# A change to a kernel

A Trainium2 kernel in Tile. Each change is traced through the code before it is run; then its result is given, and at the end why.

## The inputs

The reference program's inputs, by name, type and shape:

~~~text
x: float32 [8, 256, 512]
ctx_2048: float32 [8, 256, 512]
mask_1x1xSxS2_fc1: float32 [1, 1, 256, 256]
mask_Bx1xSxS2_ff1: float32 [8, 1, 256, 256]
L0_xattn_w_q: float32 [512, 512]
L0_xattn_w_k: float32 [512, 512]
L0_xattn_w_v: float32 [512, 512]
L0_xattn_w_o: float32 [512, 512]
L0_xattn_alpha: float32 []
L1_xattn_Wqkv0: float32 [3072, 256]
L1_xattn_Wqkv1: float32 [3072, 256]
L1_xattn_Winj0: float32 [3072, 256]
L1_xattn_Winj1: float32 [3072, 256]
L1_xattn_Wo: float32 [256, 1024]
L1_xattn_bo: float32 [256]
L1_xattn_r_w_bias: float32 [16, 64]
L2_xattn_ln1_s: float32 [512]
L2_xattn_ln1_b: float32 [512]
L2_xattn_w_qkv: float32 [512, 1536]
L2_xattn_b_qkv: float32 [1536]
L2_xattn_w_ao: float32 [512, 512]
L2_xattn_b_ao: float32 [512]
L2_xattn_ln2_s: float32 [512]
L2_xattn_ln2_b: float32 [512]
L2_xattn_w_q: float32 [512, 512]
L2_xattn_b_q: float32 [512]
L2_xattn_w_kv: float32 [512, 1024]
L2_xattn_b_kv: float32 [1024]
L2_xattn_w_co: float32 [512, 512]
L2_xattn_b_co: float32 [512]
L2_xattn_ln3_s: float32 [512]
L2_xattn_ln3_b: float32 [512]
L2_xattn_w1: float32 [512, 2048]
L2_xattn_b1: float32 [2048]
L2_xattn_w2: float32 [2048, 512]
L2_xattn_b2: float32 [512]
L3_xattn_ln1_w: float32 [512]
L3_xattn_ln1_b: float32 [512]
L3_xattn_ln2_w: float32 [512]
L3_xattn_ln2_b: float32 [512]
L3_xattn_maa_x: float32 [512]
L3_xattn_maa_w1: float32 [512, 160]
L3_xattn_maa_w2: float32 [5, 32, 512]
L3_xattn_maa_stack: float32 [1, 5, 512]
L3_xattn_time_decay: float32 [512]
L3_xattn_td_w1: float32 [512, 64]
L3_xattn_td_w2: float32 [64, 512]
L3_xattn_u: float32 [32, 16, 1]
L3_xattn_Wr: float32 [512, 512]
L3_xattn_Wk: float32 [512, 512]
L3_xattn_Wv: float32 [512, 512]
L3_xattn_Wg: float32 [512, 512]
L3_xattn_Wo: float32 [512, 512]
L3_xattn_gn_w: float32 [512]
L3_xattn_gn_b: float32 [512]
L3_xattn_ffn_maa_k: float32 [512]
L3_xattn_ffn_maa_r: float32 [512]
L3_xattn_Wfk: float32 [512, 512]
L3_xattn_Wfr: float32 [512, 512]
L3_xattn_Wfv: float32 [512, 512]
~~~

## The kernel

This version passes the check below. Parts that the changes do not touch are left out, as marked.

~~~python
import math
from contextlib import ExitStack
from functools import partial
from itertools import chain
import numpy as _np
import concourse.bass as bass
import concourse.tile as tile
from concourse import mybir
from concourse._compat import with_exitstack
from concourse.masks import make_identity
F32 = mybir.dt.float32
F32R = mybir.dt.float32r
# ... lines 13 to 19 left out
H = 512
class K:
# ... lines 22 to 25 left out
    def hi(self, eng, dst, src):
# ... lines 27 to 29 left out
        elif eng == "v":
# ... lines 31 to 33 left out
    def lo(self, eng, dst, src, hi):
        nc = self.nc
        e = nc.vector if eng == "v" else nc.gpsimd
        e.tensor_tensor(dst, src, hi.bitcast(F32), ALU.subtract)
    def split(self, hi, lo, src, e1="a", e2="v"):
        self.hi(e1, hi, src)
        self.lo(e2, lo, src, hi)
# ... lines 41 to 46 left out
def layer0(k, B, ident, xn, xT, cT, wq, wk, wv, woT, alpha, zout):
    tc, nc = k.tc, k.nc
    scale = 1.0 / math.sqrt(H)
    with ExitStack() as ctx:
        wp = ctx.enter_context(tc.tile_pool(name="l0w", bufs=1, reuse_waits="tile"))
# ... lines 52 to 56 left out
        with tc.tile_pool(name="l0s", bufs=2, reuse_waits="tile") as sp:
            for (a, b, dh, dl) in ((wk, wq, MTh, MTl), (wv, woT, WVh, WVl)):
                hl = []
                for nm, src in (("a", a), ("b", b)):
                    f = sp.tile([P, 4, H], F32, tag="wf", name="wf")
                    nc.sync.dma_start(f, src.rearrange("(c p) h -> p c h", p=P))
                    h_ = sp.tile([P, 4, H], F32R, tag="wh" + nm, name="wh")
                    l_ = sp.tile([P, 4, H], F32R, tag="wl" + nm, name="wl")
                    for c in range(4):
                        k.split(h_[:, c], l_[:, c], f[:, c], "a", "v")
                    hl.append((h_, l_))
# ... lines 68 to 72 left out
        ip = ctx.enter_context(tc.tile_pool(name="l0i", bufs=2, reuse_waits="tile"))
        sp = ctx.enter_context(tc.tile_pool(name="l0t", bufs=2, reuse_waits="tile"))
        s2 = ctx.enter_context(tc.tile_pool(name="l0sm", bufs=3, reuse_waits="tile"))
        pp = ctx.enter_context(tc.tile_pool(name="l0p", bufs=2, space=PSUM, reuse_waits="tile"))
        for bp in range(B // 2):
            b0 = 2 * bp
            xc = {}
            for nm, src in (("c", cT), ("x", xT)):
# ... lines 81 to 83 left out
                h_ = ip.tile([P, 4, 2, SH], F32R, tag=nm + "h", name="inh")
                l_ = ip.tile([P, 4, 2, SH], F32R, tag=nm + "l", name="inl")
                for c in range(4):
                    k.split(h_[:, c], l_[:, c], f[:, c], "p", "p")
                xc[nm] = (h_, l_)
# ... lines 89 to 95 left out
            for bb in range(2):
# ... lines 97 to 103 left out
                S = pp.tile([P, 2, SH], F32, tag="S", name="S")
# ... lines 105 to 119 left out
                T = pp.tile([P, 2, SH], F32, tag="T", name="T")
                for st in range(2):
                    for it in range(2):
                        nc.tensor.transpose(T[:, st, it * P:it * P + P], Pm[:, it, st * P:st * P + P], ident)
                Th = s2.tile([P, 2, SH], F32R, name="Th"); Tl = s2.tile([P, 2, SH], F32R, name="Tl")
                k.split(Th, Tl, T)
# ... lines 126 to 134 left out
def layer1(k, B, ident, z, u, w, woT, bo, rwb, zout):
    tc, nc = k.tc, k.nc
    NP = 8
    NU = (B // 2) * NP
    ET = mybir.EngineType
    with ExitStack() as ctx:
# ... lines 141 to 179 left out
        def acts(bp, q):
            d = A[bp]
            f, c = d["f", q], q % 2
            h_ = zp.tile([P, 2, 512], F32R, tag=f"{q}h", name="zh")
            l_ = zp.tile([P, 2, 512], F32R, tag=f"{q}l", name="zl")
            k.split(h_, l_, f, "a", "v" if q % 2 or bp == 0 else "p")
            d[q] = h_, l_
# ... lines 187 to 200 left out
        def gemm(un, t, i, part):
# ... lines 202 to 215 left out
            if i == 0:
                if t == 0:
                    d["X1"], d["X2"] = xp.tile([P, 2, 2, 512], F32R, tag="X1", name="X1"), X2s[un % 2]
                elif t == 1:
# ... lines 220 to 232 left out
            def rest():
# ... lines 234 to 239 left out
                if i == 1:
                    a_, b_ = (d["X2"][0:64], d["X1"][0:64]) if t == 0 else (d["K1"][64:128], d["K1"][0:64])
                    for bb in range(2):
                        k.hi("p", a_[:, bb], b_[:, bb].bitcast(F32))
            posts.append((act, rest if t < 2 else None))
        def turn_v(un, bb):
# ... lines 246 to 250 left out
            posts.append((lambda: nc.scalar.copy(v, ps), None))
# ... lines 252 to 279 left out
        def pv(un, g):
# ... lines 281 to 292 left out
            elif j > 1:
                nc.vector.tensor_tensor(d["Q", bb], d["Q", bb], Pt, ALU.add)
            if j == 3:
                av = d["av", bb] = ap_.tile([P, 512], F32, tag="av", name="av", bufs=3)
                posts.append((lambda: nc.scalar.copy(av, pav), None))
# ... lines 298 to 303 left out
        def sums(un):
# ... lines 305 to 317 left out
            posts.append((spread, None))
# ... lines 319 to 353 left out
        def outproj(un, bb, ot):
# ... lines 355 to 359 left out
            posts.append((lambda: nc.vector.tensor_tensor(acc[:, ot, bb], acc[:, ot, bb], po, ALU.add), None))
        def centre(bp, bb):
# ... lines 362 to 374 left out
            posts.append((None, post))
        def variance(bp, bb):
# ... lines 377 to 383 left out
            posts.append((None, lambda: nc.vector.tensor_copy(d["va"][:, 4 * bb:4 * bb + 4], ps)))
# ... lines 385 to 393 left out
        def normed(bp, bb):
# ... lines 395 to 402 left out
            posts.append((None, post))
# ... lines 404 to 417 left out
        for un in range(-1, NU + 1):
            cur, nxt, prv = 0 <= un < NU, un + 1 < NU, un >= 1
            end, last = un == NU, un == NU - 1
            bp = (un - 2) // NP
            done = un >= 2 and (un - 2) % NP == NP - 1 and not end
            for s in range(16):
# ... lines 424 to 431 left out
                if prv and s == 0:
                    pv(un - 1, 7)
                    posts.pop()[0]()
# ... lines 435 to 459 left out
                if prv and not end:
# ... lines 461 to 465 left out
                    if s in (9, 12):
                        heads(un - 1, s // 12, "av" if last else "ap")
                    if s in (11, 12, 14, 15):
                        outproj(un - 1, s // 14, s % 2 if s > 12 else s - 11)
# ... lines 470 to 476 left out
                if un >= 3 and (un - 3) % NP == NP - 1 and not end and s < 5:
                    if s % 2:
                        spread_dev((un - 3) // NP, s // 2)
                    elif s:
                        normed((un - 3) // NP, s // 4)
                if un + 2 < NU:
                    if s in (4, 10, 14):
                        weights(un + 2, {4: 1, 10: 0, 14: 2}[s])
                    if s in (2, 7):
                        load_w(un + 2, s // 7 * 2)
                if un + 3 < NU and s == 12:
                    load_w(un + 3, 1)
                if cur and s == 3:
                    load_wo(un)
                if un + 2 < NU:
                    if (un + 2) % NP == 0:
                        b1 = (un + 2) // NP
                        if s in (5, 6):
                            raw(b1, s - 5)
                        if s >= 12:
                            acts(b1, s - 12)
                        if s in (12, 13):
                            raw(b1, s - 10)
                if last:
                    if s == 10:
                        sums_now(un, 0)
                    if s == 13:
                        sums_now2(un, 0)
                        wo_split(un)
                if end:
                    bp = NU // NP - 1
                    if s == 0:
                        sums_now(un - 1, 1)
                        heads(un - 1, 0, "av")
                        outproj(un - 1, 0, 0)
                        outproj(un - 1, 0, 1)
                    if s == 1:
                        sums_now2(un - 1, 1)
                        heads(un - 1, 1, "av")
                        centre(bp, 0)
                        outproj(un - 1, 1, 0)
                        outproj(un - 1, 1, 1)
                    if s == 2:
                        variance(bp, 0)
                    if s == 3:
                        centre(bp, 1)
                    if s == 4:
                        variance(bp, 1)
                    if s == 5:
                        deviation(bp)
                        for bb in range(2):
                            spread_dev(bp, bb)
                            normed(bp, bb)
def ln_rows(k, pool, dst, src, n):
    nc = k.nc
    mv = pool.tile([P, n, 2], F32, tag="mv", name="mv")
    for i in range(n):
        st = pool.tile([P, 6], F32, tag="st", name="st")
        nc.vector.bn_stats(st, src[i])
        nc.vector.bn_aggr(mv[:, i], st)
    sd = pool.tile([P, n], F32, tag="sd", name="sd")
    nc.scalar.activation(sd, mv[:, :, 1], AF.Sqrt, bias=k.eps)
    rd = pool.tile([P, n], F32, tag="rd", name="rd")
    nc.vector.reciprocal(rd, sd)
    for i in range(n):
        nc.vector.tensor_scalar(dst[i], src[i], mv[:, i, 0:1], rd[:, i:i + 1], ALU.subtract, ALU.mult)
def attention(k, B, ident, xin, xout, wq, wk, wv, wo, bq, bk, bv, bo, lns, lnb, mask, kvT):
    tc, nc = k.tc, k.nc
    HD = 32
    scale = 1.0 / math.sqrt(HD)
    self_kv = kvT is None
    NB = B // 2
    with ExitStack() as ctx:
        E = ctx.enter_context
        sp = E(tc.tile_pool(name="atp", bufs=4, reuse_waits="tile"))
        ip = E(tc.tile_pool(name="ati", bufs=1, reuse_waits="tile"))
        sm = E(tc.tile_pool(name="atm", bufs=4, reuse_waits="tile"))
        cp = E(tc.tile_pool(name="atc", bufs=1, reuse_waits="tile"))
        hl = E(tc.tile_pool(name="ath", bufs=1, reuse_waits="tile"))
        cp2 = E(tc.tile_pool(name="atd", bufs=1, reuse_waits="tile"))
        qp = E(tc.tile_pool(name="atq", bufs=2, reuse_waits="tile"))
        xp = E(tc.tile_pool(name="atx", bufs=2, reuse_waits="tile"))
        pg = E(tc.tile_pool(name="atg", bufs=2, space=PSUM, reuse_waits="tile"))
# ... lines 560 to 566 stand in the diff
            for bb in range(2):
                nc.sync.dma_start(xi[:, 2 * bb:2 * bb + 2], xin[2 * bp + bb].rearrange("(t p) e -> p t e", p=P))
        def load_mask(b):
            key = b if mask.shape[0] > 1 else 0
            if key not in masks:
                m = xp.tile([P, 2, SH], F32, tag="mk", name="mk", bufs=min(2, mask.shape[0]))
                nc.sync.dma_start(m, mask[key].rearrange("(t p) j -> p t j", p=P))
                masks[key] = [m]
            masks[b] = masks[key]
        def mask_term(b):
            if len(masks[b]) == 1:
                c = xp.tile([P, 2, SH], F32, tag="mc", name="mc", bufs=min(2, mask.shape[0]))
                nc.vector.tensor_scalar(c, masks[b][0], 1.0, 10000.0 / scale, ALU.subtract, ALU.mult)
                masks[b].append(c)
        load_in(0)
        def col(nm, a):
            t = ip.tile([P, 4], F32, name=nm)
            nc.sync.dma_start(t, a)
            return t
        s_, b_ = col("lns", lns), col("lnb", lnb)
        def pre(eng, ins):
            if eng in k.mark:
                tc.add_manual_dep(k.mark[eng], getattr(ins, "ins", ins).name, mybir.DependencyInfo(mybir.DependencyClass.NoSync, mybir.DependencyReason.DATA))
        def weight(nm, src, bias, normed):
            h_, l_ = W[nm] = [(cp2 if nm == "v" else cp).tile([P, 4, H], F32R, name="w" + nm + e) for e in "hl"]
            s3 = src.rearrange("(c p) n -> p c n", p=P)
            B_[nm] = col("b" + nm, bias)
            W["f", nm] = []
            for c0 in (0, 2):
                f = sp.tile([P, 2, H], F32, tag="T", name="wst")
                nc.sync.dma_start(f, s3[:, c0:c0 + 2])
                for c in (c0, c0 + 1):
                    x = f[:, c - c0]
                    W["f", nm].append(x)
                    if normed:
                        ins = nc.scalar.activation(h_[:, c], x, AF.Identity, scale=s_[:, c:c + 1])
                        low = nc.vector.scalar_tensor_tensor(l_[:, c], x, s_[:, c:c + 1], h_[:, c].bitcast(F32), ALU.mult, ALU.subtract)
                    else:
                        ins = nc.scalar.copy(h_[:, c], x)
                        k.lo("p", l_[:, c], x, h_[:, c])
                    if nm != "v":
                        pre("a", ins)
                        if normed:
                            pre("v", low)
        def lift(nm):
            ps = pg.tile([P, 4], F32, tag="g", name="lift")
            for t in range(4):
                for c in range(4):
                    nc.tensor.matmul(ps[:, t:t + 1], W["f", nm][c][:, t * P:t * P + P], b_[:, c:c + 1], start=(c == 0), stop=(c == 3))
            nc.vector.tensor_tensor(B_[nm], B_[nm], ps, ALU.add)
        W, B_ = {}, {}
        W = {}
        def stats(bp, tks):
            d = S[bp]
            if "mv" not in d:
                d["mv"] = sm.tile([P, 4, 2], F32, tag="mv", name="mv", bufs=2)
            for tk in tks:
                st = sm.tile([P, 6], F32, tag="st", name="st")
                for ins in (nc.vector.bn_stats(st, d["xi"][:, tk]), nc.vector.bn_aggr(d["mv"][:, tk], st)):
                    if bp == 0:
                        pre("v", ins)
        def deviation(bp):
            d = S[bp]
            d["sd"] = sm.tile([P, 4], F32, tag="sd", name="sd", bufs=2)
            ins = nc.scalar.activation(d["sd"], d["mv"][:, :, 1], AF.Sqrt, bias=k.eps)
            if bp == 0:
                pre("a2", ins)
        def norm(bp, tks):
            d = S[bp]
            if 0 in tks:
                d["rd"] = sm.tile([P, 4], F32, tag="rd", name="rd", bufs=2)
                nc.vector.reciprocal(d["rd"], d["sd"])
            rd = d["rd"]
            for tk in tks:
                x = d["xi"][:, tk]
                ins = nc.vector.tensor_scalar(x, x, d["mv"][:, tk, 0:1], rd[:, tk:tk + 1], ALU.subtract, ALU.mult)
                if bp == 0:
                    pre("v2", ins)
        def turn(bp, tk):
            d = S[bp]
            if tk == 0:
                d["x"] = [hl.tile([P, 4, 512], F32R, tag=n, name=n) for n in ("xh", "xl")]
                if self_kv:
                    d["kv"] = d["x"]
            ps = pg.tile([P, 4, P], F32, tag="g", name="g")
            sl = slice(tk * P, tk * P + P)
            h_, l_ = d["x"][0][:, :, sl], d["x"][1][:, :, sl]
            def pe():
                for c in range(4):
                    nc.tensor.transpose(ps[:, c], d["xi"][:, tk, c * P:c * P + P], ident)
            if tk % 2:
                L["pe"].append(pe)
# ... lines 659 to 665 stand in the diff
                    nc.tensor.matmul(ps, lh, rh, start=(i == 0), stop=False)
                    nc.tensor.matmul(ps, lh, rl, start=False, stop=False)
                    nc.tensor.matmul(ps, ll, rh, start=False, stop=(i == 3))
            some(0)
            L["pe"].append(lambda: some(2))
        def load_kv(bp, c):
            d = S[bp]
            if c == 0:
                d["kv"] = [xp.tile([P, 4, 2, SH], F32R, tag=n, name=n, bufs=1).rearrange("p c b s -> p c (b s)") for n in ("kh", "kl")]
            f = xp.tile([P, 2, SH], F32, tag="kf", name="kf")
            nc.sync.dma_start(f, kvT[2 * bp:2 * bp + 2, c * P:c * P + P].rearrange("b p s -> p b s"))
            L["pool"].append(lambda: k.split(d["kv"][0][:, c], d["kv"][1][:, c], f.rearrange("p b s -> p (b s)"), "p", "p"))
        def qk(bp, t, nm):
            d = S[bp]
            xh, xl = d["x"] if nm == "q" else d["kv"]
            os_ = slice(t * P, t * P + P)
            ps = pg.tile([P, 2, SH], F32, tag="g", name="g")
            halves(ps, [(W[nm][0][:, c, os_], W[nm][1][:, c, os_], xh[:, c], xl[:, c]) for c in range(4)])
            T = d[nm, t] = qp.tile([96, 4, 2, SH], F32R, tag=nm, name=nm)
            bias = B_[nm]
            r0 = 64 if nm == "q" else 32
            full = [xp.tile([P, 512], F32R, tag=e + "f", name="full") for e in "hl"]
            pv_ = ps.rearrange("p b s -> p (b s)")
            def low():
                nc.vector.scalar_tensor_tensor(full[1], pv_, bias[:, t:t + 1], full[0].bitcast(F32), ALU.add, ALU.subtract)
                for f, r in zip(full, (0, r0)):
                    for h in range(4):
                        nc.sync.dma_start(T[r:r + 32, h].rearrange("p b s -> p (b s)").bitcast(F32), f[32 * h:32 * h + 32].bitcast(F32))
# ... lines 694 to 700 stand in the diff
            ps = pg.tile([P, H], F32, tag="g", name="g")
            halves(ps, [(d["kv"][0][:, c, sl], d["kv"][1][:, c, sl], W["v"][0][:, c], W["v"][1][:, c]) for c in range(4)])
            V = d["v", tk] = xp.tile([P, H], F32, tag="V", name="V", bufs=6)
            L["act"].append(lambda: nc.scalar.copy(V, ps))
        def outproj(bp, tk):
            d = S[bp]
            b, r0 = 2 * bp + tk // 2, tk % 2 * P
            sl = slice(tk * P, tk * P + P)
            ps = pg.tile([P, H], F32, tag="g", name="g")
            def pe(c0):
                for c in (c0, c0 + 1):
                    nc.tensor.matmul(ps, d["av", c][:, sl], W["o"][:, c], start=(c == 0), stop=(c == 3))
            pe(0)
            L["pe"].append(lambda: pe(2))
            xr = d["xr", tk]
            def post():
                nc.vector.tensor_tensor(xr, xr, ps, ALU.add)
                L["store"].append(lambda: nc.scalar.dma_start(xout[b, r0:r0 + P], xr))
            L["dve"].append(post)
        def load_xr(bp, tk):
            b, r0 = 2 * bp + tk // 2, tk % 2 * P
            xr = S[bp]["xr", tk] = xp.tile([P, H], F32, tag="xr", name="xr", bufs=2)
            nc.sync.dma_start(xr, xin[b, r0:r0 + P])
            L["pool"].append(lambda: nc.gpsimd.tensor_tensor(xr, xr, bot, ALU.add))
        def scores(u):
            bp, t, bb, hp = u
            d = S[bp]
            ps = d["S", u] = p_s.tile([P, 2, 2, SH], F32, tag="S", name="S")
            for h2 in range(2):
                for it in range(2):
                    h = 2 * hp + h2
                    nc.tensor.matmul(ps[:, h2, it], d["q", t][:, h, bb, it * P:it * P + P], d["k", t][:, h, bb], start=True, stop=True)
        def soft(u):
            bp, t, bb, hp = u
            d = S[bp]
            m, c = masks[2 * bp + bb]
            T = d["T", u] = sp.tile([P, 2, 2, SH], F32, tag="T", name="T")
            nc.vector.tensor_tensor(T, d["S", u], m.unsqueeze(1).broadcast_to((P, 2, 2, SH)), ALU.mult)
            mx = sm.tile([P, 4], F32, tag="mx", name="mx")
            for i in range(4):
                sl = T[:, i // 2, i % 2]
                nc.vector.tensor_tensor_reduce(sl, sl, c[:, i % 2], 1.0, -3.0e38, ALU.add, ALU.max, mx[:, i:i + 1])
            nb = d["nb", u] = sm.tile([P, 4], F32, tag="nb", name="nb")
            nc.vector.tensor_scalar(nb, mx, -scale, None, ALU.mult)
        def expo(u, rows):
            d = S[u[0]]
            if 0 in rows:
                d["sums", u] = sm.tile([P, 4], F32, tag="sums", name="sums")
            for i in rows:
                sl = d["T", u][:, i // 2, i % 2]
                nc.scalar.activation(sl, sl, AF.Exp, bias=d["nb", u][:, i:i + 1], scale=scale, accum_out=d["sums", u][:, i:i + 1])
        def scale_p(u):
            d = S[u[0]]
            r = sm.tile([P, 4], F32, tag="r", name="r")
            nc.vector.reciprocal(r, d["sums", u])
            for i in range(4):
                sl = d["T", u][:, i // 2, i % 2]
                nc.gpsimd.tensor_scalar(sl, sl, r[:, i:i + 1], 1.0, ALU.mult, ALU.mult)
        def flip(u, h2):
            d = S[u[0]]
            Tp = p_a.tile([P, 2, SH], F32, tag="T", name="Tp")
            for jt in range(2):
                for it in range(2):
                    nc.tensor.transpose(Tp[:, jt, it * P:it * P + P], d["T", u][:, h2, it, jt * P:jt * P + P], ident)
            d["PT", u, h2] = xp.tile([P, 2, SH], F32, tag="PT", name="PT", bufs=5)
            return lambda: nc.scalar.copy(d["PT", u, h2], Tp)
        def pv(u):
            bp, t, bb, hp = u
            if hp == 0:
                return None
            d = S[bp]
            if bb == 0:
                d["av", t] = xp.tile([P, 512], F32, tag="av", name="av", bufs=6)
            pa = p_a.tile([P, SH], F32, tag="av", name="pa")
            for jt in range(2):
                for h in range(4):
                    o = t * P + 32 * h
                    nc.tensor.matmul(pa[32 * h:32 * h + 32], d["v", 2 * bb + jt][:, o:o + 32], d["PT", (bp, t, bb, h // 2), h % 2][:, jt],
                                     start=(jt == 0), stop=(jt == 1), tile_position=(0, 32 * h))
            return lambda: nc.scalar.activation(d["av", t][:, bb * SH:bb * SH + SH], pa, AF.Identity, bias=B_["v"][:, t:t + 1])
        unit = lambda n: (n // 16, n % 16 // 4, n % 4 // 2, n % 2)
        NS = 16 * NB
        pv_copy, dev = None, []
        for n in range(-13, NS + 9):
# ... lines 785 to 790 stand in the diff
            if 4 <= n < NS + 4:
                flip(unit(n - 4), 0)()
            if pv_copy:
                pv_copy()
# ... lines 795 to 801 stand in the diff
                last = bp == NB - 1
                first = bp == 0
                if r == -19:
                    load_in(bp)
                if r == -13 and first:
                    weight("q", wq, bq, True)
                    weight("k", wk, bk, self_kv)
                    for nm in "qk" if self_kv else "q":
                        lift(nm)
                st = (-12, -11) if first else (-15, -14)
                if r in st:
                    stats(bp, (0, 1) if r == st[0] else (2, 3))
                if r == st[1]:
                    dev.append(bp)
                st = (-10, -9, -8, -7) if first else (-13, -11, -9, -7)
                if r in st:
                    norm(bp, (st.index(r),))
                if r == -6 and first:
                    weight("v", wv, bv, self_kv)
                    if self_kv:
                        lift("v")
                    W["o"] = cp2.tile([P, 4, H], F32, name="wot")
                    nc.sync.dma_start(W["o"], wo.rearrange("(c p) n -> p c n", p=P))
                    bot = cp2.tile([P, H], F32, name="bot")
                    nc.sync.dma_start(bot, bo.broadcast_to((P, H)))
                if r in (-1, 1):
                    load_mask(2 * bp + (r + 1) // 2)
                if r in (0, 2):
                    mask_term(2 * bp + r // 2)
                if r in (-6, -5):
                    if not self_kv:
                        load_kv(bp, 2 * r + 12)
                        load_kv(bp, 2 * r + 13)
                    turn(bp, 2 * r + 12)
                    turn(bp, 2 * r + 13)
                if r in (-4, -1, 3, 7):
                    qk(bp, (r + 5) // 4, "q")
                if r in (-3, 1, 5, 9):
# ... lines 840 to 869 stand in the diff
    tc, nc = k.tc, k.nc
    NB = B // 2
    with ExitStack() as ctx:
        E = ctx.enter_context
        cp = E(tc.tile_pool(name="mlc", bufs=1, reuse_waits="tile"))
        st = E(tc.tile_pool(name="mlst", bufs=3, reuse_waits="tile"))
        xp = E(tc.tile_pool(name="mlx", bufs=1, reuse_waits="tile"))
        sm = E(tc.tile_pool(name="mlm", bufs=4, reuse_waits="tile"))
        hp = E(tc.tile_pool(name="mlh", bufs=3, reuse_waits="tile"))
        pg = E(tc.tile_pool(name="mlg", bufs=4, space=PSUM, reuse_waits="tile"))
        p_o = E(tc.tile_pool(name="mlo", bufs=1, space=PSUM, reuse_waits="tile"))
        rows = lambda x, bp: x[2 * bp:2 * bp + 2].rearrange("b (t p) e -> p (b t) e", p=P)
        X, W1, W2, q_ = {}, {}, {}, []
        def load(dst, src):
            if q_:
                with tc.issue_after(q_[-1]):
                    ins = nc.sync.dma_start(dst, src)
            else:
                ins = nc.sync.dma_start(dst, src)
            q_.append(getattr(ins, "ins", ins))
        def load_in(bp):
            X["xi"] = xp.tile([P, 4, H], F32, tag="xi", name="xi")
            load(X["xi"], rows(xin, bp))
        def normed(bp):
            ln_rows(k, sm, [X["xi"][:, tk] for tk in range(4)], [X["xi"][:, tk] for tk in range(4)], 4)
        def turn(bp, tk):
            if tk == 0:
                X[bp] = [xp.tile([P, 4, 512], F32R, tag=n, name=n, bufs=2) for n in ("xh", "xl")]
            ps = pg.tile([P, 4, P], F32, tag="g", name="g")
            for c in range(4):
                nc.tensor.transpose(ps[:, c], X["xi"][:, tk, c * P:c * P + P], ident)
            xa = hp.tile([P, 4, P], F32, tag="gl", name="xa", bufs=2)
            for c in range(4):
                nc.scalar.activation(xa[:, c], ps[:, c], AF.Identity, bias=b_[:, c:c + 1], scale=s_[:, c:c + 1])
            k.split(X[bp][0][:, :, tk * P:tk * P + P], X[bp][1][:, :, tk * P:tk * P + P], xa, "p", "v")
        load_in(0)
        s_ = cp.tile([P, 4], F32, name="s_")
        load(s_, lns)
        b_ = cp.tile([P, 4], F32, name="b_")
        load(b_, lnb)
        b1t = cp.tile([P, 16], F32, name="b1t")
        load(b1t, b1)
        def weight1(q):
            W1[q] = [cp.tile([P, 4, 512], F32R, name=f"w1{e}{q}") for e in "hl"]
            for c0 in (0, 2):
                f = st.tile([P, 2, 512], F32, tag="w", name="wst")
                load(f, w1.rearrange("(c p) n -> p c n", p=P)[:, c0:c0 + 2, q * 512:q * 512 + 512])
                for c in (c0, c0 + 1):
                    k.split(W1[q][0][:, c], W1[q][1][:, c], f[:, c - c0], "a", "v")
        def weight2(f0):
            W2[f0] = [cp.tile([P, 2, H], F32R, name=f"w2{e}{f0}") for e in "hl"]
            f = st.tile([P, 2, 512], F32, tag="w", name="wst")
            load(f, w2.rearrange("(c p) n -> p c n", p=P)[:, 2 * f0:2 * f0 + 2])
            for c in range(2):
                k.split(W2[f0][0][:, c], W2[f0][1][:, c], f[:, c], "a", "p")
        weight1(0)
        normed(0)
        for tk in range(4):
            turn(0, tk)
        b2t = cp.tile([P, H], F32, name="b2t")
        load(b2t, b2.broadcast_to((P, H)))
        for bp in range(NB):
            xh, xl = X[bp]
            po = [p_o.tile([P, H], F32, tag=f"o{tk}", name="po") for tk in range(4)]
            def second(f, hh, hl):
                wh, wl = (w[:, f % 2] for w in W2[f // 2])
                for tk in range(4):
                    sl = slice(tk * P, tk * P + P)
                    for q, (a, b) in enumerate(((hh, wh), (hh, wl), (hl, wh))):
                        nc.tensor.matmul(po[tk], a[:, sl], b, start=(f == 0 and q == 0), stop=(f == 15 and q == 2))
            prev = []
            for f in range(16):
                ps = pg.tile([P, 512], F32, tag="g", name="g")
                fs = slice(f % 4 * P, f % 4 * P + P)
                wh, wl = W1[f // 4]
                k.mm3(ps, [(wh[:, c, fs], wl[:, c, fs], xh[:, c], xl[:, c]) for c in range(4)])
                g = hp.tile([P, 512], F32, tag="gl", name="gl", bufs=2)
                nc.scalar.activation(g, ps, AF.Gelu_apprx_tanh, bias=b1t[:, f:f + 1])
                hh = hp.tile([P, 512], F32R, tag="hh", name="hh")
                hl = hp.tile([P, 512], F32R, tag="hl", name="hl")
                k.split(hh, hl, g, "v", "v")
                prev.append((f, hh, hl))
# ... lines 952 to 955 left out
                if len(prev) > 2:
                    second(*prev.pop(0))
                if bp + 1 < NB:
                    if f == 1:
                        load_in(bp + 1)
                    elif f == 4:
                        normed(bp + 1)
                    elif f in (9, 10, 11, 12):
# ... lines 964 to 980 left out
def layer3a(k, B, ident, xin, gout, oout, st0, s0, w):
    tc, nc = k.tc, k.nc
    with ExitStack() as ctx:
        E = ctx.enter_context
        cp = E(tc.tile_pool(name="tmc", bufs=1, reuse_waits="tile"))
        pg = E(tc.tile_pool(name="tmg", bufs=5, space=PSUM, reuse_waits="tile"))
        def const(nm, a):
            t = cp.tile(list(a.shape), F32, name=nm)
# ... lines 989 to 991 left out
        ap_ = E(tc.tile_pool(name="tma", bufs=2, reuse_waits="tile"))
# ... lines 993 to 1021 left out
        def mix(b, j):
            q, r0 = divmod(32 * j, P)
            rs = slice(r0, r0 + 32)
            (xxh, xxl), out = S[b]["xx"], []
            for c2 in range(2):
                ps = pg.tile([P, 2, SH], F32, tag="g", name="g")
                for e in range(2):
                    cs = slice((2 * c2 + e) * P, (2 * c2 + e) * P + P)
                    for i, (a, b_) in enumerate(((m2h, xxh), (m2h, xxl), (m2l, xxh))):
                        nc.tensor.matmul(ps[:, e], a[rs, q, cs], b_[rs, q], start=(i == 0), stop=(i == 2), tile_position=(r0, 0))
                out.append(ps)
# ... lines 1033 to 1036 left out
                nc.vector.scalar_tensor_tensor(x[:, c], d["ps", j][c // 2][:, c % 2], ms[:, j, c:c + 1], d["sx"][:, c], ALU.add, ALU.mult)
# ... lines 1038 to 1049 left out
        def keep(b, nm, n, j, c2):
            if c2 == 0:
                S[b][nm] = ap_.tile([P, 4, SH], F32, tag=nm, name=nm)
            nc.scalar.copy(S[b][nm][:, 2 * c2:2 * c2 + 2], project(b, n, j, c2))
        def proj(b, r):
# ... lines 1055 to 1059 left out
            elif r == -5:
                xi = d["xi"]
                ln_rows(k, sm, [xi[:, it] for it in range(2)], [xi[:, it] for it in range(2)], 2)
            elif r == -4:
# ... lines 1064 to 1071 left out
            elif r == -3:
# ... lines 1073 to 1080 left out
                for q, (o0, n) in enumerate(((0, 128), (128, 32))):
# ... lines 1082 to 1086 left out
                    d["xt"].append(t)
            elif r == -2:
# ... lines 1089 to 1094 left out
            elif r == -1:
                mixed(b, 2)
            elif r == 0:
                keep(b, "v", "Wv", 2, 0)
                mix(b, 0)
            elif r == 1:
# ... lines 1101 to 1103 left out
                later.append((d["vv"].rearrange("(c p) t -> p c t", p=P), d["v"]))
            elif r == 2:
                keep(b, "k", "Wk", 0, 0)
                mix(b, 3)
            elif r == 3:
# ... lines 1109 to 1111 left out
            elif r == 4:
# ... lines 1113 to 1115 left out
            elif r == 5:
# ... lines 1117 to 1123 left out
            elif r == 6:
# ... lines 1125 to 1134 left out
            if r in (6, 7):
# ... lines 1136 to 1138 left out
                if r == 7:
                    later.append((gout[b].rearrange("(c p) t -> p c t", p=P), d["g"]))
# ... lines 1141 to 1183 left out
        def store(b, c):
# ... lines 1185 to 1192 left out
            if c == 3:
                later.append((oout[b].rearrange("(t p) e -> p t e", p=P), on))
        unit = lambda n: (n // 8, n % 8 // 2, n % 2)
        E(tc.manual_schedule(engines={mybir.EngineType.Pool, mybir.EngineType.DVE, mybir.EngineType.PE}))
        NS = 8 * B
        for n in range(-14, NS + 3):
            if -4 <= n < NS - 4 and n % 2 == 0:
                load_A(*unit(n + 4)[:2])
            if -2 <= n < NS - 2:
                kv(*unit(n + 2))
            while later:
                nc.gpsimd.dma_start(*later.pop(0))
            if 0 < n <= NS:
                reduce(*unit(n - 1))
            if 1 < n <= NS + 1 and n % 2 == 1:
                store(*unit(n - 2)[:2])
            if -1 <= n < NS - 1 and n % 2 == 1:
                bonus(*unit(n + 1)[:2])
# ... lines 1211 to 1214 left out
            if 0 <= n < NS:
                scan(*unit(n))
def layer3b(k, B, ident, xin, gin, oin, xout, st0, w):
    tc, nc = k.tc, k.nc
    NB = B // 2
    with ExitStack() as ctx:
# ... lines 1221 to 1229 left out
        S = {}
# ... lines 1231 to 1242 left out
        def const(nm, a):
            t = cp.tile(list(a.shape), F32, name=nm)
# ... lines 1245 to 1251 left out
        def weight(n):
            h_ = wp.tile([P, 4, H], F32R, name=n + "h")
            l_ = wp.tile([P, 4, H], F32R, name=n + "l")
            for c0 in (0, 2):
                f = xp.tile([P, 2, H], F32, tag="wst", name="wst")
                nc.sync.dma_start(f, rows(n)[:, c0:c0 + 2])
                for c in range(2):
                    k.split(h_[:, c0 + c], l_[:, c0 + c], f[:, c], "a", "p")
                yield
            WR[n] = h_, l_
# ... lines 1262 to 1360 left out
        for bp in range(NB):
# ... lines 1362 to 1366 left out
def tile_kernel(ctx, tc, *aps):
    a = dict(zip(_ORDER, aps))
    B = 8
    nc = tc.nc
    k = K(tc)
    cp = ctx.enter_context(tc.tile_pool(name="const", bufs=1))
# ... lines 1373 to 1392 left out
def _layouts(i):
# ... lines 1394 to 1398 left out
    cols = lambda v: v.reshape(-1, P).T
    row = lambda v: v.reshape(1, -1)
    x, c = g["x"], g["ctx_2048"]
    B = x.shape[0]
    w1 = _np.stack([_np.stack([l1(f"{n}{h}") for n in ("Wqkv", "Winj")]) for h in range(2)])
    w1 = w1.reshape(2, 2, 3, 8, P, 2, P).transpose(3, 6, 2, 0, 1, 5, 4)
    d = {
        "x": x, "ctx": c, "xT": x.transpose(0, 2, 1), "cT": c.transpose(0, 2, 1),
        "l0_wq": l0("w_q"), "l0_wk": l0("w_k"), "l0_wv": l0("w_v"), "l0_woT": l0("w_o").T, "l0_alpha": l0("alpha").reshape(1, 1),
        "l1_w": w1, "l1_woT": l1("Wo").T.reshape(8, P, SH).transpose(1, 0, 2), "l1_bo": l1("bo").reshape(2, P).T, "l1_rwb": l1("r_w_bias").reshape(8, P).T,
# ... lines 1409 to 1420 left out
    for n in ("Wr", "Wk", "Wv", "Wg", "Wo", "Wfk", "Wfr", "Wfv"):
        d[n] = l3(n).T
# ... lines 1423 to 1433 left out
def kernel(**inputs):
# ... lines 1435 to 1440 left out
    _ORDER.clear()
    for name, v in _layouts(inputs).items():
        v = _np.ascontiguousarray(v)
        arrays[f"in_{name}_dram"] = v
        _ORDER.append(name)
        args.append(nc.dram_tensor(f"in_{name}_dram", v.shape, _mybir.dt.from_np(v.dtype), kind="ExternalInput").ap())
    _ORDER.append("out")
    args.append(nc.dram_tensor("out_0_dram", (8, SH, H), F32, kind="ExternalOutput").ap())
# ... lines 1449 to 1452 left out
~~~

## The check

Each version is built for the chip and then run in the instruction-level simulator with its race detector on. The run must end, and the outputs must be finite and agree with the reference within bounds. A version can fail by a data race, a semaphore race, a deadlock, NaN or inf, wrong values, a read of memory that it has not written, or a refusal by the build. The simulator fills memory that was never written with NaN and refuses most reads of bytes that still belong to an earlier tile. Tile gives a tile its slot at its first write; tiles of one tag take their slots in the order in which the code first writes them, while other ready work may be reordered; a deadlock over slots is found when the kernel is built. The race detector takes semaphore waits and drains, with what follows from them, as order. Queue order serves between TensorE's matmuls and transposes, except in the row-tile case below; on another engine it does not order a compute instruction's write after an earlier compute instruction's read, whatever the distance. It also counts as data races, when nothing orders them, two engines on one PSUM bank and 32-partition quadrant, reads included; two matmuls from different row tiles of one tiling mode into one bank and quadrant; and two Pool instructions in which different Q7 cores both read or both write the same 16 partitions, the cores being counted from each operand's start partition. A wait on an engine's compute instruction covers its earlier compute instructions. Most reads of SBUF or PSUM bytes last written under another tensor's name are refused, padding included.

## Change 1, to the kernel above

~~~diff
--- before.py
+++ after.py
@@ -560,7 +560,8 @@
         p_s = E(tc.tile_pool(name="ats", bufs=2, space=PSUM, reuse_waits="tile"))
         p_a = E(tc.tile_pool(name="ata", bufs=1, space=PSUM, reuse_waits="tile"))
         S, masks = {}, {}
-        L = {n: [] for n in ("early", "act", "low", "dve", "pool", "store", "pe")}
+        L = {n: [] for n in ("pe", "early", "act", "dve", "pool", "store")}
+        dups = [[], [], [], []]
         def load_in(bp):
             d = S[bp] = {}
             xi = d["xi"] = ip.tile([P, 4, H], F32, tag="xi", name="xi")
@@ -659,7 +660,7 @@
             else:
                 pe()
             L["early"].append(lambda: k.hi("a", h_, ps))
-            L["low"].append(lambda: k.lo("v", l_, ps, h_))
+            L["dve"].append(lambda: k.lo("v", l_, ps, h_))
         def halves(ps, terms):
             def some(i0):
                 for i, (lh, ll, rh, rl) in list(enumerate(terms))[i0:i0 + 2]:
@@ -694,7 +695,7 @@
             L["act"].append(lambda: nc.scalar.activation(full[0], pv_, AF.Identity, bias=bias[:, t:t + 1]))
             L["dve"].append(low)
             for h in (0, 2):
-                L["pool"].append(partial(k.hi, "p", T[96 - r0:128 - r0, h:h + 2], T[0:32, h:h + 2].bitcast(F32)))
+                dups[-1].append(partial(k.hi, "p", T[96 - r0:128 - r0, h:h + 2], T[0:32, h:h + 2].bitcast(F32)))
         def value(bp, tk):
             d = S[bp]
             sl = slice(tk * P, tk * P + P)
@@ -785,6 +786,7 @@
             if n == -4:
                 ET = mybir.EngineType
                 E(tc.manual_schedule(engines={ET.PE, ET.DVE, ET.Pool, ET.Activation, ET.SP}))
+            late = []
             pool, L["pool"], store, L["store"] = L["pool"], [], L["store"], []
             if 3 <= n < NS + 3:
                 scale_p(unit(n - 3))
@@ -795,7 +797,8 @@
                 pv_copy = None
             for f in store:
                 f()
-            for f in pool:
+            dups.append([])
+            for f in dups.pop(0) + pool:
                 f()
             for bp in range(NB):
                 r = n - 16 * bp
@@ -840,30 +843,42 @@
                     qk(bp, (r + 3) // 4, "k")
                 if r in (-2, 0, 2, 4):
                     value(bp, r // 2 + 1)
-                o = (20, 21, 22, 23) if last else (20, 22, 24, 27)
+                o = (20, 21, 22, 23) if last else (22, 24, 26, 27)
                 if r + 2 in o:
                     load_xr(bp, o.index(r + 2))
-                if r in o:
+                if r in o and (last or r < 26):
                     outproj(bp, o.index(r))
+                elif r in o:
+                    late.append(partial(outproj, bp, o.index(r)))
             if 5 <= n < NS + 5:
                 pv_copy = pv(unit(n - 5))
             flip1 = flip(unit(n - 4), 1) if 4 <= n < NS + 4 else None
-            for f in L["pe"] + L["early"]:
+            for f in L["pe"]:
                 f()
             if 0 <= n < NS:
                 scores(unit(n))
             if 2 <= n < NS + 2:
-                expo(unit(n - 2), range(4))
+                expo(unit(n - 2), (0, 1))
             if flip1:
                 flip1()
-            for f in L["act"] + L["low"]:
+            for f in L["early"]:
+                f()
+            if 2 <= n < NS + 2:
+                expo(unit(n - 2), (2, 3))
+            for f in L["act"]:
                 f()
             if 1 <= n < NS + 1:
                 soft(unit(n - 1))
             for f in L["dve"]:
                 f()
-            for nm in ("pe", "early", "act", "low", "dve"):
+            for nm in ("pe", "early", "act", "dve"):
                 L[nm].clear()
+            for f in late:
+                f()
+                for g in L["pe"] + L["dve"]:
+                    g()
+                L["pe"].clear()
+                L["dve"].clear()
             if dev:
                 deviation(dev.pop())
 def mlp(k, B, ident, xin, xout, w1, b1, w2, b2, lns, lnb):
~~~

### Trace

1. The hunks, in order.
- `L` loses "low"; `dups` is new, four empty lists.
- `turn`: the `k.lo("v", l_, ps, h_)` of tags xh/xl, which reads a PSUM "g" tile, moves to `L["dve"]`.
- `qk`: the Pool copies into `T[96 - r0:128 - r0]` (tags q, k, pool atq, bufs=2) move to `dups[-1]`.
- `late = []` per step.
- `dups.append([])`, then `dups.pop(0) + pool`.
- `o` for non-last pairs becomes (22, 24, 26, 27), and outproj at 26 and 27 is deferred. This touches tags xr (2), av (6) and g (2).
- End of step: "early" moves after `flip1`, `expo` is split in two, and the `late` drain is added.

2. Delay of the dups. Each step appends one list and pops one, so four remain. `dups[-1]` at step n is the list appended at step n. Three lists precede it, popped at n+1, n+2 and n+3, so it runs at step n+4, in the pool section. With `L["pool"]` it ran at n+1.

3. First reader of the duplicated rows. `scores` reads `d["q", t][:, h, bb, ...]` and `d["k", t][:, h, bb]` over all 96 partitions. `unit(n)` gives t = n % 16 // 4, so tile t is first read at r = 4t, in code placed after the pool section.
- q: r = -4, -1, 3, 7 give t = 0, 1, 2, 3. Dups run at r = 0, 3, 7, 11, against first reads at 0, 4, 8, 12.
- k: r = -3, 1, 5, 9 give t = 0, 1, 2, 3. Dups run at r = 1, 5, 9, 13, against first reads at 0, 4, 8, 12.

Is the k tile read before its copy is traced? For q, t = 0, the pop at step 0 precedes `scores(unit(0))` in the same step, so q is in time for all four t. For k every t is one step late.

4. Recheck of the k figures. The condition is `if r in (-3, 1, 5, 9):` followed by `qk(bp, (r + 3) // 4, "k")`. At n = -3, bp = 0, r = -3, t = 0.
- Loop start n = -13: after the append and pop, four lists remain.
- At n = -3 the list X is appended, the oldest is popped, the queue is [a, b, c, X], and `qk` fills X.
- n = -2 pops a, n = -1 pops b, n = 0 pops c (appended at n = -4, holding q's copies), and n = 1 pops X.

The count in step 3 stands: k's copies are traced at n = 1, and `scores(unit(0))` at n = 0.

5. Which bytes are missing. For k, `r0 = 32`. `low()` DMAs `full[0]` to `T[0:32, h]` and `full[1]` to `T[32:64, h]`. The only writer of `T[64:96]` is the deferred `k.hi("p", T[64:96, h:h + 2], T[0:32, h:h + 2]...)`. At n = 0, u = (0, 0, 0, 0), and the matmul reads `d["k", 0][:, h, 0]` for h = 0, 1, partitions 0 to 95. Partitions 64 to 95 of that tile have no writer traced before the read.

Tile records dependencies from each tile's access history in trace order. The later copy into `T[64:96, 0:2]` therefore becomes a write after the read and waits for the matmul. The tile holds its slot by then, since the DMAs at n = -3 wrote rows 0 to 63. The matmul thus reads partitions 64 to 95 of the slot as earlier layers' pools or another tile left them, or unwritten. The check refuses most reads of bytes last written under another tensor's name. This happens on every schedule, at the first `scores` of the first attention call.

A middle trip behaves alike. For k, t = 2 is allocated at r = 5, first read at r = 8 and copied at r = 9, and rows 64 to 95 still belong to tile t = 0 of that slot. The last case, t = 3 of bp = 3, is read at n = 60 and copied at n = 61.

6. Does the late copy deadlock at build? The copy at n = 1 on Pool waits for `scores(unit(0))` on PE. That matmul waits on q's copies (Pool, n = 0, earlier) and on a free "S" slot. Neither depends on the n = 1 copy, so no cycle forms. The k slot for t = 2 is first written by the DMAs at r = 5. It needs tile 0 released, whose last reader is at r = 3 and whose copy is at r = 1, and both come earlier in code order.

7. Tag "g", 2 slots, in `turn`. At r = -6, `turn` 0 writes its transposes at once and `turn` 1 defers them to `L["pe"]`. Both tiles are read by "early" and then `L["dve"]` in the same step, and `k.hi` writes `h_` before `k.lo` reads it, because the "early" drain precedes the "dve" drain. At most two g tiles are wanted per step, given what else falls there for the previous pair (r' = r + 16).
- r = -6, -5 meet r' = 10, 11, which have no g use. `qk` k sits at r' = 9, in its own step.
- The Activation and DVE reads of one bank are ordered through the dependency on `h_`.

8. Tag "g" with the new `o`, where r' = r - 16 for the next pair.
- r = 22 and 24 meet r' = 6 and 8, with no `qk` or `value`, so one tile each.
- r = 26 meets r' = 10 with two `turn` tiles of the pair after (r'' = -6), and r = 27 meets r'' = -5. That makes three tiles. The outproj is deferred to `late`, after the "dve" drain has traced the last readers of both turn tiles, so the third tile waits on earlier instructions only.
- `post` appends to `L["store"]`, which is drained at the next step.

9. Tag xr, 2 slots. Loads fall at r = 20, 22, 24, 25, outproj at 22, 24, 26, 27, and stores at 23, 25, 27, 28.
- Load 2 (r = 24) needs tile 0, stored at 23.
- Load 3 (r = 25) needs tile 1. The store loop of step 25 is traced before the bp loop.
- For the last pair, loads start at n = 66, and the previous pair's last store is at n = 32 + 28 = 60.
- Each `bot` add runs one step after its load, before `post`.

10. Tag av, 6 slots. Tiles are first written at the `pv_copy` of r = 8, 12, 16, 20. The next pair's third tile needs this pair's first slot at r = 16 + 16 = 32, after the last outproj at 27. The last `pv_copy` of a pair is at r = 21, before outproj at 22.

11. `expo`. `if 0 in rows` allocates `sums` in the (0, 1) call, and the (2, 3) call reuses `d["sums", u]`. All four columns are written before `scale_p` reads them at the next step.

12. Weighing. The slot counts for g, xr, av, q and k close in code order, so the build is expected to finish without a cycle. One fault is certain: the copy that fills partitions 64 to 95 of each k tile is traced one step after the first `scores` that reads them. The run should stop at `scores(unit(0))` on a read of bytes that the tile has not written. NaN in "S" would be the form only if those bytes were untouched and the read let through. Wrong values would come later still.

Verdict before the run: it reads memory that it has not written, or goes out of bounds (chance of passing: 4 in 100).

### Result

The version read memory that it had not written, or went out of bounds.

~~~text
RuntimeError: Attempt to read data for sbuf tensor k_13670 (id: 1513) accessed memory that's potentially conflicting with
  - K1_12791 (line 220, id: 1411)
~~~

## Trying a fix

Step 5 found it: k_13670 (id 1513) is the first k tile, read on partitions 64 to 95 before their copy. Those bytes still belong to layer1's K1_12791 (id 1411, line 220). Appending k's copies to `dups[-2]` gives a delay of three steps, which every k tile needs.

~~~diff
--- before.py
+++ after.py
@@ -696,5 +696,5 @@
             L["dve"].append(low)
             for h in (0, 2):
-                dups[-1].append(partial(k.hi, "p", T[96 - r0:128 - r0, h:h + 2], T[0:32, h:h + 2].bitcast(F32)))
+                dups[-1 if nm == "q" else -2].append(partial(k.hi, "p", T[96 - r0:128 - r0, h:h + 2], T[0:32, h:h + 2].bitcast(F32)))
         def value(bp, tk):
             d = S[bp]
~~~

The k copies now run at r = 0, 4, 8, 12, in the pool section ahead of the first `scores` of each t; q keeps its four steps. Copies for q and k then share the step r = 0, but both use the same two cores from partition 0 and write disjoint rows. No tile or slot is added. The remaining risk is a second fault in the deferred outproj or the moved drains, hidden until now; the traced counts for g, xr and av speak against it. Chance of passing: 87 in 100.

The patched version passed the check.

The run confirms that the patch cures the fault: each k copy is traced before the first `scores` of its tile; the version was not run on a chip. It gives up one step of delay for k, while q keeps four and every other hunk stays. The try's "three steps, which every k tile needs" is too strict: three is the most that works, so `L["pool"]`, with its delay of one step, would also do for k.

## Why change 1 failed

The rule is that Tile draws dependencies in trace order: for the bytes it reads, a matmul waits only for writes traced before it, and a later copy into them waits for the matmul. Before the change `L["pool"]` traced the copy at n+1, ahead of every first read.

By the code, a chip would be harmed too: heads 0 and 1 of each k tile would, for `bb = 0` only, multiply q's low part by stale rows (size of the error not run).

The trace in hindsight. The forecast before the run of change 1 was right. Steps 3 to 5 decided it, and their counts hold.

Step 7, "At most two g tiles are wanted per step", is false: three are wanted at n = 26, 27, 42 and 43, as step 8 then counts, and at n = -6 when `kvT` is None, where `lift("v")` adds one.

Step 10, "`pv_copy` of r = 8, 12, 16, 20", is false: the first writes fall at r = 7, 11, 15, 19. The reuse therefore falls at r = 31, not "32", still after the outproj at 27.

The result settles step 12's doubt: the bytes belonged to `K1`, so the read was refused. Step 12's "close in code order" is false for xr in the last pair: load 2 at r = 20 is traced before tile 0's store at r = 21. The first kernel has the same order there and passed, as did the patched version.

Step 5 relied on the left-out body of `k.hi` writing its `dst`.

To carry over. When a write is deferred through a delay queue in a software-pipelined Tile loop, count the step at which it is traced for each producer's schedule (here q and k differ). Compare that step with the step and position of the first read of those partitions.
